# A change to a kernel

A Trainium2 kernel in raw Bass. Each change is traced through the code before it is run; then its result is given, and at the end why.

## The inputs

From the reference program:

~~~python
kernel_name = 'mk_dlrm_tower_d1_rec_r8_0c9b43'
~~~

The reference program's inputs, by name, type and shape:

~~~text
dense_ctx: float32 [512, 16]
ids: int32 [512, 32]
tbl_0: float32 [12500, 64]
tbl_1: float32 [12500, 64]
tbl_2: float32 [1250, 64]
tbl_3: float32 [12500, 64]
tbl_4: float32 [1250, 64]
tbl_5: float32 [1250, 64]
tbl_6: float32 [12500, 64]
tbl_7: float32 [1250, 64]
tbl_8: float32 [125000, 64]
tbl_9: float32 [1250, 64]
tbl_10: float32 [1000, 64]
tbl_11: float32 [1000, 64]
tbl_12: float32 [12500, 64]
tbl_13: float32 [1250, 64]
tbl_14: float32 [125000, 64]
tbl_15: float32 [1250, 64]
tbl_16: float32 [125000, 64]
tbl_17: float32 [1000, 64]
tbl_18: float32 [12500, 64]
tbl_19: float32 [12500, 64]
tbl_20: float32 [1250, 64]
tbl_21: float32 [1250, 64]
tbl_22: float32 [1000, 64]
tbl_23: float32 [1250, 64]
tbl_24: float32 [1000, 64]
tbl_25: float32 [1250, 64]
tbl_26: float32 [1250, 64]
tbl_27: float32 [1250, 64]
tbl_28: float32 [1000, 64]
tbl_29: float32 [1000, 64]
tbl_30: float32 [1250, 64]
tbl_31: float32 [1000, 64]
W_top1: float32 [208, 512]
b_top1: float32 [512]
W_top2: float32 [512, 256]
b_top2: float32 [256]
W_top3: float32 [256, 1]
L0_rec_W0: float32 [128, 1024]
L0_rec_b0: float32 [128]
L0_rec_W1: float32 [128, 2048]
L0_rec_b1: float32 [128]
~~~

## The kernel

This version passes the check below.

~~~python
from contextlib import ExitStack
import numpy as np
import concourse.bass as bass
from concourse import mybir
ALU = mybir.AluOpType
ACT = mybir.ActivationFunctionType
AX_X = mybir.AxisListType.X
F32 = mybir.dt.float32
F32R = mybir.dt.float32r
U32 = mybir.dt.uint32
P = 128
F = 32
D = 64
O = 128
H = O // 2
TB = 8
N = TB * D
Q = 4
FQ = F // Q
C0 = 5
C1 = H * F // P
NBUF = 4
PAIR = 2
BANKS = 6
RING = 8
ZRING = 4
LAG = 6
READ0, SUM0, COPY0 = 6, 7, 7
READ1, SUM1 = 6, 7
INDEX_SLOT, GATHER_SLOTS, HI_SLOT, LO_SLOT =  1, (2, 4), 10, 11
ORDER1 = [(n % Q) * (C1 // Q) + n // Q for n in range(C1)]
SLOTS = [
    (0, [4], "vector", 5), (0, [0, 1], "pool", 2), (1, ORDER1[0:2], "pool", 0), (1, ORDER1[2:4], "vector", 2),
    (0, [2, 3], "pool", 4), (1, ORDER1[4:5], "pool", 1), (1, ORDER1[5:6], "vector", 3),
    (1, ORDER1[6:8], "vector", 4), (1, ORDER1[8:10], "pool", 0), (1, ORDER1[10:12], "vector", 2),
    (1, ORDER1[12:14], "pool", 4), (1, ORDER1[14:16], "pool", 0),
]
S = len(SLOTS)
FIRST0, LAST0, FIRST1, LAST1 = 0, 4, 2, S - 1
POOL_SLOTS = [s for s in range(S) if SLOTS[s][2] == "pool"]
def rounds(total, most):
    short = -total % most
    full = (total - short * (most - 1)) // most
    assert full * most + short * (most - 1) == total and full >= 0
    return [b for r in range(full + short) for b in range(most if r < full else most - 1)]
PART_BUFFERS = rounds(NBUF * S, RING)
Z_BUFFERS = rounds(NBUF * len(POOL_SLOTS), ZRING)
def banks_of(s):
    return range(SLOTS[s][3], SLOTS[s][3] + len(SLOTS[s][1]))
def slots_of(i, tiles):
    return [s for s in range(S) if (i > 0 if SLOTS[s][0] else i < tiles)]
def constants():
    row_f = np.full(P, -1)
    for q in range(Q):
        for part in range(2):
            for m in range(FQ):
                row_f[q * 32 + part * FQ + m] = q * FQ + m
    sel0 = np.zeros((P, C0, P), np.float32)
    for k in range(C0):
        for g in range(4):
            for i in range(F):
                shift = 16 if k == 4 else 4 * k + g
                sel0[row_f == (i + shift) % F, k, g * F + i] = 1.0
    sel1 = np.zeros((P, C1 // Q, P), np.float32)
    for c in range(C1 // Q):
        for j in range(2):
            sel1[(row_f >= 0) & (row_f % FQ == 2 * c + j), c, j * H:(j + 1) * H] = 1.0
    both = np.concatenate([sel0, sel1, np.eye(P, dtype=np.float32)[:, None, :]], axis=1)
    return np.ascontiguousarray(both.reshape(P, -1))
def dlrm_tower(nc, dense, ids, offsets, table, Wt1, bt1, Wt2, bt2, Wt3, W0, b0, W1, b1, consts, out):
    B, ND = dense.shape
    TILES = B // TB
    BG = B // P
    M1, M2 = Wt1.shape[1], Wt2.shape[1]
    K1, K2 = M1 // P, M2 // P
    NC = C0 + C1 // Q + 1
    GJ = TB * F // P
    x_dram = nc.dram_tensor("x_dram", (F, B, D), F32).ap()
    parts_dram = nc.dram_tensor("parts_dram", (2, F, B, D), F32).ap()
    everything = [(i, s) for i in range(TILES + 1) for s in slots_of(i, TILES)]
    def number(i, model, s, which=("pool", "vector")):
        chosen = [g for g in everything if SLOTS[g[1]][2] in which]
        per = sum(x[2] in which for x in SLOTS)
        at = chosen.index((model, s))
        return i * per + (at - model * per)
    def before(i, model, s, lag):
        at = everything.index((model, s)) - lag
        return at_group(i, model, at) if at >= 0 else None
    def at_group(i, model, at):
        mi, ms = everything[at]
        return i + (mi - model) if mi != model else i, mi, ms
    def last_user(i, model, s, buffer):
        for at in range(everything.index((model, s)) - 1, -1, -1):
            if buffer(*everything[at]) == buffer(model, s):
                return at_group(i, model, at)
        return None
    def last_in_banks(i, model, s):
        banks, found = set(banks_of(s)), []
        for at in range(everything.index((model, s)) - 1, -1, -1):
            if banks & set(banks_of(everything[at][1])):
                banks -= set(banks_of(everything[at][1]))
                found.append(at_group(i, model, at))
        return found
    def part_buffer(model, s):
        return PART_BUFFERS[model % NBUF * S + s]
    def z_buffer(model, s):
        return Z_BUFFERS[model % NBUF * len(POOL_SLOTS) + POOL_SLOTS.index(s)] if s in POOL_SLOTS else None
    with ExitStack() as ctx:
        def sb(name, shape, dt=F32):
            return ctx.enter_context(nc.sbuf_tensor(name, shape, dt))
        def pb(name, shape):
            return ctx.enter_context(nc.psum_tensor(name, shape, F32))
        def sem(name):
            return ctx.enter_context(nc.semaphore(name))
        idx = sb("idx", [P, TILES * GJ], mybir.dt.int32)
        off = sb("off", [P, 1], mybir.dt.int32)
        idx_now = sb("idx_now", [P, GJ], mybir.dt.int32)
        emb = sb("emb", [P, NBUF, GJ, D])
        emb_hi = sb("emb_hi", [P, NBUF, GJ, D], F32R)
        emb_lo = sb("emb_lo", [P, NBUF, GJ, D], F32R)
        const = sb("const", [P, NC, P])
        sel = sb("sel", [P, NC - 1, P], F32R)
        ident = const[:, NC - 1, :]
        w0s = sb("w0s", [P, 20, F])
        w_hi = sb("w_hi", [P, C0 + C1, P], F32R)
        w_lo = sb("w_lo", [P, C0 + C1, P], F32R)
        b0_sb = sb("b0_sb", [P, 1])
        b1_sb = sb("b1_sb", [P, 1])
        x4 = sb("x4", [P, NBUF, N])
        parts = sb("parts", [P, NBUF, N], F32R)
        hid = sb("hid", [P, NBUF, N])
        z = sb("z", [P, ZRING, PAIR, N])
        z_hi = sb("z_hi", [P, RING, PAIR, N], F32R)
        z_lo = sb("z_lo", [P, RING, PAIR, N], F32R)
        z_flat = z[:, :, :, :].rearrange("p b k n -> p (b k n)")
        w0 = z_flat[:, 0:F * F]
        w1 = z_flat[:, F * F:F * F + H * F].rearrange("p (h m) -> p h m", m=F)
        w1s = hid[:, :, :].rearrange("p b n -> p (b n)").rearrange("p (m h) -> p m h", h=H)
        direct1 = sb("direct1", [P, N])
        dense_sb = sb("dense_sb", [P, BG, ND])
        zA = sb("zA", [P, B])
        zB = sb("zB", [P, B])
        wtA = sb("wtA", [P, M1])
        wtB = sb("wtB", [P, M1])
        wt2 = sb("wt2", [P, K1, M2])
        wt3 = sb("wt3", [P, K2])
        bt1_sb = sb("bt1_sb", [P, K1])
        bt2_sb = sb("bt2_sb", [P, K2])
        h1 = z_flat[:, 0:K1 * B].rearrange("p (k b) -> p k b", k=K1)
        h2 = z_flat[:, K1 * B:(K1 + K2) * B].rearrange("p (k b) -> p k b", k=K2)
        y = sb("y", [1, B])
        spread = pb("spread", [P, BANKS, N])
        out0 = pb("out0", [P, N])
        out1 = pb("out1", [P, N])
        mlp3 = spread[0:1, BANKS - 1, :]
        WGROUP = 3
        WGROUPS = (C0 + C1) // WGROUP
        def w_bank(g):
            return spread[:, 2 * (g % 3), 0:WGROUP * P].rearrange("p (c n) -> p c n", n=P)
        def spread_of(s):
            return spread[:, SLOTS[s][3]:SLOTS[s][3] + len(SLOTS[s][1]), :]
        def mlp1(k):
            return spread[:, k, :]
        def mlp2(k):
            return (out0, out1)[k][:, :]
        idx_in = sem("idx_in")
        gathered = [sem(f"gathered{k}") for k in range(NBUF)]
        cut_hi = sem("cut_hi")
        cut_lo = sem("cut_lo")
        stored = [sem(f"stored{k}") for k in range(NBUF)]
        idx_ready = sem("idx_ready")
        idx_copied = sem("idx_copied")
        w_in = sem("w_in")
        c_in = sem("c_in")
        m_in = sem("m_in")
        dense_t_done = sem("dense_t_done")
        hid_done = sem("hid_done")
        zeroed = sem("zeroed")
        parts_zeroed = sem("parts_zeroed")
        sel_done = sem("sel_done")
        w0s_done = sem("w0s_done")
        w1s_done = sem("w1s_done")
        transposed = sem("transposed")
        w_hi_done = sem("w_hi_done")
        w_lo_done = sem("w_lo_done")
        rem_w_done = sem("rem_w_done")
        dense_done = sem("dense_done")
        x_in = [sem(f"x_in{k}") for k in range(NBUF)]
        spread_done = sem("spread_done")
        mult_done = sem("mult_done")
        hi_done = sem("hi_done")
        pool_lo_done = sem("pool_lo_done")
        dve_lo_done = sem("dve_lo_done")
        prod_done = sem("prod_done")
        direct0_done = sem("direct0_done")
        out1_read = sem("out1_read")
        sum0_done = sem("sum0_done")
        sum1_done = sem("sum1_done")
        m1_done = sem("m1_done")
        h1_done = sem("h1_done")
        m2_done = sem("m2_done")
        h2_done = sem("h2_done")
        m3_done = sem("m3_done")
        y_done = sem("y_done")
        y_out = sem("y_out")
        LOADS = 16 * (Q + Q)
        STORES = 16 * 3
        GATHERS = 16 * GJ
        FIRST, LAST = 2, TILES - NBUF - 2
        TURNS = (LAST - FIRST) // NBUF
        assert (LAST - FIRST) % NBUF == 0
        def iterations(eng, body):
            for i in range(FIRST):
                body(i, i)
            with eng.Fori(0, TURNS) as turn:
                for r in range(NBUF):
                    body(turn * NBUF + (FIRST + r), FIRST + NBUF + r)
            for i in range(LAST, TILES + 1):
                body(i, i)
        def after_slot(model, s, slot):
            here = slots_of(model, TILES)
            return s == slot or (slot not in here and s == here[-1])
        def landed(i, model, each):
            first = model % NBUF
            return (i - (first - NBUF)) * (each // NBUF)
        block = ctx.enter_context(nc.Block())
        @block.sync
        def _(sp):
            sp.dma_start(idx[:, :], ids).then_inc(idx_in, 16)
            sp.dma_start(off[:, :], offsets).then_inc(idx_in, 16)
            sp.dma_start(w0, W0).then_inc(w_in, 16)
            sp.dma_start(w1, W1.rearrange("o (h m) -> o h m", m=F)).then_inc(w_in, 16)
            sp.dma_start(const[:, :, :], consts.rearrange("p (n m) -> p n m", m=P)).then_inc(c_in, 16)
            def store(t, model):
                buf, rows = model % NBUF, bass.ds(t * TB, TB)
                sp.wait_ge(cut_lo, t + 1)
                for src, dst in ((emb, x_dram), (emb_hi, parts_dram[0]), (emb_lo, parts_dram[1])):
                    src = src[:, buf, :, :] if src is emb else src[:, buf, :, :].bitcast(F32)
                    sp.dma_start(dst[:, rows, :].rearrange("f (b j) d -> b f (j d)", j=GJ), src.rearrange("p j d -> p (j d)")).then_inc(stored[buf], 16)
            x_cols = x_dram.rearrange("f b d -> f (b d)")
            p_cols = parts_dram.rearrange("r (q m) b d -> q r m (b d)", q=Q)
            def load(t, model):
                buf, cols = model % NBUF, bass.ds(t * N, N)
                sp.wait_ge(stored[buf], landed(t, model, STORES))
                for q in range(Q):
                    sp.dma_start(parts[q * 32:q * 32 + 2 * FQ, buf, :].bitcast(F32), p_cols[q, :, :, cols]).then_inc(x_in[buf], 16)
                for q in range(Q):
                    sp.dma_start(x4[q * 32:q * 32 + F, buf, :], x_cols[:, cols]).then_inc(x_in[buf], 16)
            store(0, 0)
            sp.wait_ge(parts_zeroed, 1)
            for t in range(1, NBUF):
                load(t - 1, t - 1)
                store(t, t)
            def body(i, model):
                if model + NBUF < TILES:
                    store(i + NBUF, model + NBUF)
                if model + NBUF - 1 < TILES:
                    sp.wait_ge(spread_done, number(i, model, slots_of(model, TILES)[-1]) + 1)
                    load(i + (NBUF - 1), model + NBUF - 1)
            iterations(sp, body)
            sp.wait_ge(y_done, 1)
            sp.dma_start(out.rearrange("(a b) n -> a (b n)", a=1), y[:, :]).then_inc(y_out, 16)
            sp.wait_ge(y_out, 16)
        @block.gpsimd
        def _(pool):
            nc.gpsimd.memset(wtA[:, :], 0.0).then_inc(zeroed, 1)
            nc.gpsimd.memset(zA[:, :], 0.0).then_inc(zeroed, 1)
            pool.wait_ge(idx_ready, 1)
            def gather(indices, buf, j):
                pool.indirect_dma_start(
                    emb[:, buf, j, :], None, table,
                    bass.IndirectOffsetOnAxis(ap=indices.bitcast(U32), axis=0),
                ).then_inc(gathered[buf], 16)
            for t in range(NBUF):
                for j in range(GJ):
                    gather(idx[:, t * GJ + j:t * GJ + j + 1], t, j)
            def body(i, model):
                buf = model % NBUF
                for s in slots_of(model, TILES):
                    if s in POOL_SLOTS:
                        pool.wait_ge(hi_done, number(i, model, s) + 1)
                        at, k = part_buffer(model, s), len(SLOTS[s][1])
                        nc.gpsimd.tensor_tensor(z_lo[:, at, 0:k, :], z[:, z_buffer(model, s), 0:k, :],
                                                z_hi[:, at, 0:k, :].bitcast(F32), ALU.subtract).then_inc(pool_lo_done, 1)
                    if model + NBUF < TILES:
                        if s == INDEX_SLOT:
                            pool.wait_ge(gathered[(model - 1) % NBUF], landed(i + (NBUF - 1), model + NBUF - 1, GATHERS))
                            pool.wait_ge(stored[buf], landed(i, model, STORES))
                            nc.gpsimd.tensor_copy(idx_now[:, :], idx[:, bass.ds((i + NBUF) * GJ, GJ)]).then_inc(idx_copied, 1)
                            pool.wait_ge(idx_copied, i + 1)
                        for j in range(GJ):
                            if after_slot(model, s, GATHER_SLOTS[j]):
                                gather(idx_now[:, j:j + 1], buf, j)
            iterations(pool, body)
        @block.scalar
        def _(act):
            act.dma_start(b0_sb[:, :], b0.rearrange("(o a) -> o a", a=1)).then_inc(m_in, 16)
            act.dma_start(b1_sb[:, :], b1.rearrange("(o a) -> o a", a=1)).then_inc(m_in, 16)
            act.dma_start(dense_sb[:, :, :], dense.rearrange("(g p) n -> p g n", p=P)).then_inc(m_in, 16)
            act.wait_ge(zeroed, 2)
            act.dma_start(wtA[0:ND, :], Wt1[3 * H:3 * H + ND, :]).then_inc(m_in, 16)
            act.dma_start(wtA[H:P, :], Wt1[0:H, :]).then_inc(m_in, 16)
            act.dma_start(wtB[:, :], Wt1[H:3 * H, :]).then_inc(m_in, 16)
            act.dma_start(wt2[:, :, :], Wt2.rearrange("(k p) n -> p k n", p=P)).then_inc(m_in, 16)
            act.dma_start(wt3[:, :], Wt3.rearrange("(k p) n -> p (k n)", p=P), allow_slow_non_contiguous=True).then_inc(m_in, 16)
            act.dma_start(bt1_sb[:, :], bt1.rearrange("(k p) -> p k", p=P), allow_slow_non_contiguous=True).then_inc(m_in, 16)
            act.dma_start(bt2_sb[:, :], bt2.rearrange("(k p) -> p k", p=P), allow_slow_non_contiguous=True).then_inc(m_in, 16)
            def cut(t, model):
                buf = model % NBUF
                act.wait_ge(gathered[buf], landed(t, model, GATHERS))
                if model >= NBUF:
                    act.wait_ge(stored[buf], landed(t - NBUF, model - NBUF, STORES))
                nc.scalar.activation(emb_hi[:, buf, :, :], emb[:, buf, :, :], ACT.Copy).then_inc(cut_hi, 1)
            cut(0, 0)
            act.wait_ge(w_in, 32)
            nc.scalar.activation(w1s.rearrange("p m h -> p h m"), w1, ACT.Copy).then_inc(w1s_done, 1)
            act.wait_ge(c_in, 16)
            nc.scalar.activation(sel[:, :, :], const[:, 0:NC - 1, :], ACT.Copy).then_inc(sel_done, 1)
            for g in range(WGROUPS):
                act.wait_ge(transposed, g + 1)
                nc.scalar.activation(w_hi[:, g * WGROUP:(g + 1) * WGROUP, :], w_bank(g), ACT.Copy).then_inc(w_hi_done, 1)
            for t in range(1, NBUF):
                cut(t, t)
            act.wait_ge(m_in, 16 * 10)
            def read0(t, model):
                act.wait_ge(prod_done, number(t, model, LAST0) + 1)
                nc.scalar.activation(hid[:, model % NBUF, :], out0[:, :], ACT.Relu, bias=b0_sb[:, :]).then_inc(direct0_done, 1)
            def copy0(t, model):
                act.wait_ge(sum0_done, t + 1)
                nc.scalar.activation(hid[H:P, model % NBUF, :], out0[0:H, :], ACT.Relu, bias=b0_sb[0:H, :]).then_inc(hid_done, 1)
            def read1(t, model):
                act.wait_ge(prod_done, number(t + 1, model + 1, LAST1) + 1)
                if model > 0:
                    act.wait_ge(sum1_done, t)
                nc.scalar.activation(direct1[:, :], out1[:, :], ACT.Relu, bias=b1_sb[:, :]).then_inc(out1_read, 1)
            def sum1(t, model, row):
                if row == 0:
                    act.wait_ge(out1_read, t + 1)
                cols = direct1[:, row * D:(row + 1) * D]
                done = nc.scalar.activation(cols, cols, ACT.Copy, accum_out=zB[:, bass.ds(t * TB + row, 1)])
                if row == TB - 1:
                    done.then_inc(sum1_done, 1)
            def body(i, model):
                for s in slots_of(model, TILES):
                    k, on_pool = len(SLOTS[s][1]), s in POOL_SLOTS
                    act.wait_ge(mult_done, number(i, model, s) + 1)
                    if (old := last_user(i, model, s, part_buffer)):
                        act.wait_ge(prod_done, number(*old) + 1)
                    src = z[:, z_buffer(model, s), 0:k, :] if on_pool else spread_of(s)
                    nc.scalar.activation(z_hi[:, part_buffer(model, s), 0:k, :], src, ACT.Copy).then_inc(hi_done, 1)
                    if (model, s) == (0, LAST0):
                        read0(i, model)
                        copy0(i, model)
                    for work, last, lag in ((read0, LAST0, READ0), (copy0, LAST0, COPY0), (read1, LAST1, READ1)):
                        t, t_model, t_slot = before(i, model, s, lag) or (0, 0, None)
                        if t_slot == last and t_model > 0:
                            work(*((t, t_model) if last == LAST0 else (t - 1, t_model - 1)))
                    for row in range(TB):
                        t, t_model, t_slot = before(i, model, s, SUM1 + row // 2) or (0, 0, None)
                        if t_slot == LAST1 and t_model > 0:
                            sum1(t - 1, t_model - 1, row)
                    if model + NBUF < TILES and after_slot(model, s, HI_SLOT):
                        cut(i + NBUF, model + NBUF)
            iterations(act, body)
            for row in range(TB):
                if SUM1 + row // 2 > len(slots_of(TILES, TILES)):
                    sum1(TILES - 2, TILES - 2, row)
            read1(TILES - 1, TILES - 1)
            for row in range(TB):
                sum1(TILES - 1, TILES - 1, row)
            for k in range(K1):
                act.wait_ge(m1_done, k + 1)
                nc.scalar.activation(h1[:, k, :], mlp1(k), ACT.Relu, bias=bt1_sb[:, k:k + 1]).then_inc(h1_done, 1)
            for k in range(K2):
                act.wait_ge(m2_done, k + 1)
                nc.scalar.activation(h2[:, k, :], mlp2(k), ACT.Relu, bias=bt2_sb[:, k:k + 1]).then_inc(h2_done, 1)
            act.wait_ge(m3_done, 1)
            nc.scalar.activation(y[:, :], mlp3, ACT.Copy).then_inc(y_done, 1)
        @block.vector
        def _(dve):
            dve.wait_ge(idx_in, 32)
            nc.vector.tensor_tensor(idx[:, :], idx[:, :], off[:, 0:1].broadcast_to([P, TILES * GJ]), ALU.add).then_inc(idx_ready, 1)
            nc.vector.memset(parts[:, :, :].bitcast(F32), 0.0).then_inc(parts_zeroed, 1)
            dve.wait_ge(w_in, 32)
            step = F + 1
            def run(at, n):
                return w0[:, at:at + step * (n - 1) + 1:step]
            nc.vector.tensor_copy(w0s[:, 0, :], run(0, F))
            for s in range(1, F // 2):
                nc.vector.tensor_tensor(w0s[:, s, 0:F - s], run(s, F - s), run(F * s, F - s), ALU.add)
                nc.vector.tensor_tensor(w0s[:, s, F - s:F], run(F * (F - s), s), run(F - s, s), ALU.add)
            for r in range(4):
                nc.vector.tensor_copy(w0s[:, 16 + r, 0:F // 2], run(F // 2, F // 2))
                last = nc.vector.tensor_copy(w0s[:, 16 + r, F // 2:F], run(F * (F // 2), F // 2))
            last.then_inc(w0s_done, 1)
            for g in range(WGROUPS):
                dve.wait_ge(w_hi_done, g + 1)
                part = slice(g * WGROUP, (g + 1) * WGROUP)
                nc.vector.tensor_tensor(w_lo[:, part, :], w_bank(g), w_hi[:, part, :].bitcast(F32), ALU.subtract).then_inc(w_lo_done, 1)
            dve.wait_ge(w_lo_done, WGROUPS)
            for a in (F, 3 * F):
                last = nc.vector.tensor_copy(w_hi[a:a + F, C0 - 1, :], w_lo[a:a + F, C0 - 1, :])
            last.then_inc(rem_w_done, 1)
            dve.wait_ge(zeroed, 2)
            dve.wait_ge(dense_t_done, 1)
            nc.vector.tensor_copy(zA[0:ND, :], out0[0:ND, :]).then_inc(dense_done, 1)
            def cut(t, model):
                buf = model % NBUF
                dve.wait_ge(cut_hi, t + 1)
                nc.vector.tensor_tensor(emb_lo[:, buf, :, :], emb[:, buf, :, :], emb_hi[:, buf, :, :].bitcast(F32),
                                        ALU.subtract).then_inc(cut_lo, 1)
            for t in range(NBUF):
                cut(t, t)
            def low_parts(i, model, s):
                buf, src = part_buffer(model, s), spread_of(s)
                dve.wait_ge(hi_done, number(i, model, s) + 1)
                if SLOTS[s][1] == [C0 - 1]:
                    nc.vector.tensor_tensor(z_hi[H:P, buf, 0, :], src[H:P, 0, :], z_hi[H:P, buf, 0, :].bitcast(F32),
                                            ALU.subtract).then_inc(dve_lo_done, 1)
                else:
                    k = len(SLOTS[s][1])
                    nc.vector.tensor_tensor(z_lo[:, buf, 0:k, :], src, z_hi[:, buf, 0:k, :].bitcast(F32),
                                            ALU.subtract).then_inc(dve_lo_done, 1)
            def sum_over_d(dst, src, i, done):
                nc.vector.tensor_reduce(dst[:, bass.ds(i * TB, TB)], src.rearrange("p (b d) -> p b d", d=D),
                                        AX_X, ALU.add).then_inc(done, 1)
            def sum0(t, model):
                dve.wait_ge(direct0_done, t + 1)
                sum_over_d(zA[H:P, :], hid[H:P, model % NBUF, :], t, sum0_done)
            def body(i, model):
                for s in slots_of(model, TILES):
                    layer, k = SLOTS[s][0], len(SLOTS[s][1])
                    dve.wait_ge(spread_done, number(i, model, s) + 1)
                    if s == FIRST0:
                        dve.wait_ge(x_in[model % NBUF], landed(i, model, LOADS))
                    if s == FIRST1:
                        dve.wait_ge(hid_done, i)
                    dst = spread_of(s)
                    if s in POOL_SLOTS:
                        dst = z[:, z_buffer(model, s), 0:k, :]
                        if (old := last_user(i, model, s, z_buffer)):
                            dve.wait_ge(pool_lo_done, number(*old, ("pool",)) + 1)
                    factor = x4[:, model % NBUF, :] if layer == 0 else hid[:, (model - 1) % NBUF, :]
                    nc.vector.tensor_tensor(dst, spread_of(s),
                                            factor.unsqueeze(1).broadcast_to([P, k, N]), ALU.mult).then_inc(mult_done, 1)
                    old = before(i, model, s, 1)
                    if old and old[2] not in POOL_SLOTS and (model, s) != (1, 0):
                        low_parts(*old)
                    if (model, s) == (0, LAST0) and s not in POOL_SLOTS:
                        low_parts(i, model, s)
                    if (model, s) == (0, LAST0):
                        sum0(i, model)
                    t, t_model, t_slot = before(i, model, s, SUM0) or (0, 0, None)
                    if t_slot == LAST0 and t_model > 0:
                        sum0(t, t_model)
                    if model + NBUF < TILES and after_slot(model, s, LO_SLOT):
                        cut(i + NBUF, model + NBUF)
            iterations(dve, body)
        @block.tensor
        def _(pe):
            pe.wait_ge(c_in, 16)
            pe.wait_ge(w0s_done, 1)
            pe.wait_ge(w1s_done, 1)
            for g in range(WGROUPS):
                if g >= 3:
                    pe.wait_ge(w_lo_done, g - 2)
                for k in range(WGROUP):
                    c = g * WGROUP + k
                    src = w0s[:, 4 * c:4 * c + 4, :] if c < C0 else w1s[:, 2 * (c - C0):2 * (c - C0) + 2, :]
                    last = nc.tensor.transpose(w_bank(g)[:, k, :], src, ident)
                last.then_inc(transposed, 1)
            pe.wait_ge(m_in, 16 * 10)
            for g in range(BG):
                last = nc.tensor.transpose(out0[0:ND, g * P:(g + 1) * P], dense_sb[:, g, :], ident)
            last.then_inc(dense_t_done, 1)
            pe.wait_ge(sel_done, 1)
            pe.wait_ge(rem_w_done, 1)
            pe.wait_ge(dense_done, 1)
            def spread_group(i, model, s):
                layer, chunks, _, _ = SLOTS[s]
                if s == FIRST0:
                    pe.wait_ge(x_in[model % NBUF], landed(i, model, LOADS))
                for old in last_in_banks(i, model, s):
                    if old[2] in POOL_SLOTS:
                        pe.wait_ge(mult_done, number(*old) + 1)
                    else:
                        pe.wait_ge(dve_lo_done, number(*old, ("vector",)) + 1)
                for at, c in enumerate(chunks):
                    if layer == 0:
                        w, x = sel[:, c, :], parts[:, model % NBUF, :]
                    else:
                        q, buf = c // (C1 // Q), (model - 1) % NBUF
                        w, x = sel[32 * q:32 * q + 32, C0 + c % (C1 // Q), :], parts[32 * q:32 * q + 32, buf, :]
                    last = nc.tensor.matmul(spread_of(s)[:, at, :], w, x, start=True, stop=True)
                last.then_inc(spread_done, 1)
            def products(i, model, s):
                layer, chunks, kind, _ = SLOTS[s]
                buf, base, out_bank = part_buffer(model, s), (0, C0)[layer], (out0, out1)[layer]
                if s == FIRST0 and model > 0:
                    pe.wait_ge(hid_done, i)
                if s == FIRST1 and model > 1:
                    pe.wait_ge(out1_read, i - 1)
                pe.wait_ge(pool_lo_done if kind == "pool" else dve_lo_done, number(i, model, s, (kind,)) + 1)
                passes = []
                for at, c in enumerate(chunks):
                    passes.append((w_hi[:, base + c, :], z_hi[:, buf, at, :]))
                    if not (layer == 0 and c == C0 - 1):
                        passes.append((w_lo[:, base + c, :], z_hi[:, buf, at, :]))
                        passes.append((w_hi[:, base + c, :], z_lo[:, buf, at, :]))
                for m, (w, x) in enumerate(passes):
                    last = nc.tensor.matmul(out_bank[:, :], w, x, start=(s in (FIRST0, FIRST1) and m == 0),
                                            stop=(s in (LAST0, LAST1) and m == len(passes) - 1))
                last.then_inc(prod_done, 1)
            def body(i, model):
                for s in slots_of(model, TILES):
                    spread_group(i, model, s)
                    if (old := before(i, model, s, LAG)) and old[1] > 0:
                        products(*old)
                if model == 0:
                    for s in slots_of(model, TILES):
                        products(i, model, s)
            iterations(pe, body)
            for _, s in everything[-LAG:]:
                products(TILES, TILES, s)
            pe.wait_ge(sum0_done, TILES)
            pe.wait_ge(sum1_done, TILES)
            for k in range(K1):
                nc.tensor.matmul(mlp1(k), wtA[:, k * P:(k + 1) * P], zA[:, :], start=True, stop=False)
                nc.tensor.matmul(mlp1(k), wtB[:, k * P:(k + 1) * P], zB[:, :], start=False, stop=True).then_inc(m1_done, 1)
            for j in range(K2):
                for k in range(K1):
                    pe.wait_ge(h1_done, k + 1)
                    last = nc.tensor.matmul(mlp2(j), wt2[:, k, j * P:(j + 1) * P], h1[:, k, :], start=(k == 0), stop=(k == K1 - 1))
                last.then_inc(m2_done, 1)
            for k in range(K2):
                pe.wait_ge(h2_done, k + 1)
                last = nc.tensor.matmul(mlp3, wt3[:, k:k + 1], h2[:, k, :], start=(k == 0), stop=(k == K2 - 1))
            last.then_inc(m3_done, 1)
_WEIGHTS = ["W_top1", "b_top1", "W_top2", "b_top2", "W_top3", "L0_rec_W0", "L0_rec_b0", "L0_rec_W1", "L0_rec_b1"]
def kernel(**inputs):
    import numpy as _np
    import concourse.bacc as _bacc
    from concourse import mybir as _mybir
    from concourse.bass_utils import run_bass_kernel_spmd as _run
    nc = _bacc.Bacc("TRN2", target_bir_lowering=False, num_devices=1)
    arrays = {}
    def give(name, a):
        arrays[f"in_{name}"] = a
        return nc.dram_tensor(f"in_{name}", a.shape, _mybir.dt.from_np(a.dtype), kind="ExternalInput").ap()
    tables = [inputs[f"tbl_{f}"] for f in range(F)]
    starts = _np.cumsum([0] + [t.shape[0] for t in tables])[:F].astype(_np.int32)
    assert sum(t.shape[0] for t in tables) < 2 ** 24
    dense = give("dense_ctx", _np.ascontiguousarray(inputs["dense_ctx"]))
    lists = _np.asarray(inputs["ids"]).reshape(-1, P // F, TB * F // P, F).transpose(1, 3, 0, 2)
    ids = give("ids", _np.ascontiguousarray(lists.reshape(P, -1)))
    offsets = give("offsets", _np.ascontiguousarray(_np.tile(starts, P // F)[:, None]))
    table = give("tables", _np.concatenate(tables, axis=0))
    weights = [give(name, _np.ascontiguousarray(inputs[name])) for name in _WEIGHTS]
    consts = give("constants", constants())
    out = nc.dram_tensor("out", (inputs["ids"].shape[0], 1), _mybir.dt.float32, kind="ExternalOutput").ap()
    dlrm_tower(nc, dense, ids, offsets, table, *weights, consts, out)
    r = _run(nc, [arrays], core_ids=[0])
    return r.results[0]["out"]
~~~

## The check

Each version is built for the chip and then run in the instruction-level simulator with its race detector on. The run must end, and the outputs must be finite and agree with the reference within bounds. A version can fail by a data race, a semaphore race, a deadlock, NaN or inf, wrong values, a read of memory that it has not written, or a refusal by the build. The simulator fills memory that was never written with NaN and refuses most reads of bytes that still belong to an earlier tile. The race detector takes semaphore waits and drains, with what follows from them, as order. Queue order serves between TensorE's matmuls and transposes, except in the row-tile case below; on another engine it does not order a compute instruction's write after an earlier compute instruction's read, whatever the distance. It also counts as data races, when nothing orders them, two engines on one PSUM bank and 32-partition quadrant, reads included; two matmuls from different row tiles of one tiling mode into one bank and quadrant; and two Pool instructions in which different Q7 cores both read or both write the same 16 partitions, the cores being counted from each operand's start partition. A wait on an engine's compute instruction covers its earlier compute instructions. Most reads of SBUF or PSUM bytes last written under another tensor's name are refused, padding included.

## Change 1, to the kernel above

~~~diff
--- before.py
+++ after.py
@@ -27,7 +27,8 @@
 LAG = 6
 READ0, SUM0, COPY0 = 6, 7, 7
 READ1, SUM1 = 6, 7
-INDEX_SLOT, GATHER_SLOTS, HI_SLOT, LO_SLOT =  1, (2, 4), 10, 11
+INDEX_SLOT, GATHER_SLOTS, HI_SLOT, LO_SLOT = 1, (2, 4), 10, 11
+FIRST_CUT_SLOT = 5
 ORDER1 = [(n % Q) * (C1 // Q) + n // Q for n in range(C1)]
 SLOTS = [
     (0, [4], "vector", 5), (0, [0, 1], "pool", 2), (1, ORDER1[0:2], "pool", 0), (1, ORDER1[2:4], "vector", 2),
@@ -101,10 +102,14 @@
                 banks -= set(banks_of(everything[at][1]))
                 found.append(at_group(i, model, at))
         return found
+    def place(model, s, slots):
+        here = [x for x in slots_of(model, TILES) if x in slots]
+        at = here.index(s) + (len(slots) - len(here) if model == 0 else 0)
+        return model % NBUF * len(slots) + at
     def part_buffer(model, s):
-        return PART_BUFFERS[model % NBUF * S + s]
+        return PART_BUFFERS[place(model, s, range(S))]
     def z_buffer(model, s):
-        return Z_BUFFERS[model % NBUF * len(POOL_SLOTS) + POOL_SLOTS.index(s)] if s in POOL_SLOTS else None
+        return Z_BUFFERS[place(model, s, POOL_SLOTS)] if s in POOL_SLOTS else None
     with ExitStack() as ctx:
         def sb(name, shape, dt=F32):
             return ctx.enter_context(nc.sbuf_tensor(name, shape, dt))
@@ -171,7 +176,9 @@
         idx_ready = sem("idx_ready")
         idx_copied = sem("idx_copied")
         w_in = sem("w_in")
+        w1_in = sem("w1_in")
         c_in = sem("c_in")
+        b_in = sem("b_in")
         m_in = sem("m_in")
         dense_t_done = sem("dense_t_done")
         hid_done = sem("hid_done")
@@ -203,7 +210,7 @@
         m3_done = sem("m3_done")
         y_done = sem("y_done")
         y_out = sem("y_out")
-        LOADS = 16 * (Q + Q)
+        LOADS = 16 * (Q + 1)
         STORES = 16 * 3
         GATHERS = 16 * GJ
         FIRST, LAST = 2, TILES - NBUF - 2
@@ -217,9 +224,6 @@
                     body(turn * NBUF + (FIRST + r), FIRST + NBUF + r)
             for i in range(LAST, TILES + 1):
                 body(i, i)
-        def after_slot(model, s, slot):
-            here = slots_of(model, TILES)
-            return s == slot or (slot not in here and s == here[-1])
         def landed(i, model, each):
             first = model % NBUF
             return (i - (first - NBUF)) * (each // NBUF)
@@ -229,14 +233,15 @@
             sp.dma_start(idx[:, :], ids).then_inc(idx_in, 16)
             sp.dma_start(off[:, :], offsets).then_inc(idx_in, 16)
             sp.dma_start(w0, W0).then_inc(w_in, 16)
-            sp.dma_start(w1, W1.rearrange("o (h m) -> o h m", m=F)).then_inc(w_in, 16)
             sp.dma_start(const[:, :, :], consts.rearrange("p (n m) -> p n m", m=P)).then_inc(c_in, 16)
+            sp.dma_start(w1, W1.rearrange("o (h m) -> o h m", m=F)).then_inc(w1_in, 16)
             def store(t, model):
                 buf, rows = model % NBUF, bass.ds(t * TB, TB)
                 sp.wait_ge(cut_lo, t + 1)
                 for src, dst in ((emb, x_dram), (emb_hi, parts_dram[0]), (emb_lo, parts_dram[1])):
                     src = src[:, buf, :, :] if src is emb else src[:, buf, :, :].bitcast(F32)
-                    sp.dma_start(dst[:, rows, :].rearrange("f (b j) d -> b f (j d)", j=GJ), src.rearrange("p j d -> p (j d)")).then_inc(stored[buf], 16)
+                    dst = dst[:, rows, :].rearrange("f (b j) d -> b f (j d)", j=GJ)
+                    sp.dma_start(dst, src.rearrange("p j d -> p (j d)")).then_inc(stored[buf], 16)
             x_cols = x_dram.rearrange("f b d -> f (b d)")
             p_cols = parts_dram.rearrange("r (q m) b d -> q r m (b d)", q=Q)
             def load(t, model):
@@ -244,13 +249,23 @@
                 sp.wait_ge(stored[buf], landed(t, model, STORES))
                 for q in range(Q):
                     sp.dma_start(parts[q * 32:q * 32 + 2 * FQ, buf, :].bitcast(F32), p_cols[q, :, :, cols]).then_inc(x_in[buf], 16)
-                for q in range(Q):
-                    sp.dma_start(x4[q * 32:q * 32 + F, buf, :], x_cols[:, cols]).then_inc(x_in[buf], 16)
+                sp.dma_start(x4[:, buf, :], x_cols[:, cols].unsqueeze(0).broadcast_to([Q, F, N])).then_inc(x_in[buf], 16)
             store(0, 0)
+            store(1, 1)
             sp.wait_ge(parts_zeroed, 1)
-            for t in range(1, NBUF):
-                load(t - 1, t - 1)
-                store(t, t)
+            load(0, 0)
+            load(1, 1)
+            store(2, 2)
+            store(3, 3)
+            load(2, 2)
+            sp.wait_ge(zeroed, 2)
+            sp.dma_start(wtA[0:ND, :], Wt1[3 * H:3 * H + ND, :]).then_inc(m_in, 16)
+            sp.dma_start(wtA[H:P, :], Wt1[0:H, :]).then_inc(m_in, 16)
+            sp.dma_start(wtB[:, :], Wt1[H:3 * H, :]).then_inc(m_in, 16)
+            sp.dma_start(wt2[:, :, :], Wt2.rearrange("(k p) n -> p k n", p=P)).then_inc(m_in, 16)
+            sp.dma_start(wt3[:, :], Wt3.rearrange("(k p) n -> p (k n)", p=P), allow_slow_non_contiguous=True).then_inc(m_in, 16)
+            sp.dma_start(bt1_sb[:, :], bt1.rearrange("(k p) -> p k", p=P), allow_slow_non_contiguous=True).then_inc(m_in, 16)
+            sp.dma_start(bt2_sb[:, :], bt2.rearrange("(k p) -> p k", p=P), allow_slow_non_contiguous=True).then_inc(m_in, 16)
             def body(i, model):
                 if model + NBUF < TILES:
                     store(i + NBUF, model + NBUF)
@@ -289,22 +304,14 @@
                             nc.gpsimd.tensor_copy(idx_now[:, :], idx[:, bass.ds((i + NBUF) * GJ, GJ)]).then_inc(idx_copied, 1)
                             pool.wait_ge(idx_copied, i + 1)
                         for j in range(GJ):
-                            if after_slot(model, s, GATHER_SLOTS[j]):
+                            if s == (GATHER_SLOTS[j] if model else LAST0):
                                 gather(idx_now[:, j:j + 1], buf, j)
             iterations(pool, body)
         @block.scalar
         def _(act):
-            act.dma_start(b0_sb[:, :], b0.rearrange("(o a) -> o a", a=1)).then_inc(m_in, 16)
-            act.dma_start(b1_sb[:, :], b1.rearrange("(o a) -> o a", a=1)).then_inc(m_in, 16)
-            act.dma_start(dense_sb[:, :, :], dense.rearrange("(g p) n -> p g n", p=P)).then_inc(m_in, 16)
-            act.wait_ge(zeroed, 2)
-            act.dma_start(wtA[0:ND, :], Wt1[3 * H:3 * H + ND, :]).then_inc(m_in, 16)
-            act.dma_start(wtA[H:P, :], Wt1[0:H, :]).then_inc(m_in, 16)
-            act.dma_start(wtB[:, :], Wt1[H:3 * H, :]).then_inc(m_in, 16)
-            act.dma_start(wt2[:, :, :], Wt2.rearrange("(k p) n -> p k n", p=P)).then_inc(m_in, 16)
-            act.dma_start(wt3[:, :], Wt3.rearrange("(k p) n -> p (k n)", p=P), allow_slow_non_contiguous=True).then_inc(m_in, 16)
-            act.dma_start(bt1_sb[:, :], bt1.rearrange("(k p) -> p k", p=P), allow_slow_non_contiguous=True).then_inc(m_in, 16)
-            act.dma_start(bt2_sb[:, :], bt2.rearrange("(k p) -> p k", p=P), allow_slow_non_contiguous=True).then_inc(m_in, 16)
+            act.dma_start(b0_sb[:, :], b0.rearrange("(o a) -> o a", a=1)).then_inc(b_in, 16)
+            act.dma_start(b1_sb[:, :], b1.rearrange("(o a) -> o a", a=1)).then_inc(b_in, 16)
+            act.dma_start(dense_sb[:, :, :], dense.rearrange("(g p) n -> p g n", p=P)).then_inc(b_in, 16)
             def cut(t, model):
                 buf = model % NBUF
                 act.wait_ge(gathered[buf], landed(t, model, GATHERS))
@@ -312,16 +319,17 @@
                     act.wait_ge(stored[buf], landed(t - NBUF, model - NBUF, STORES))
                 nc.scalar.activation(emb_hi[:, buf, :, :], emb[:, buf, :, :], ACT.Copy).then_inc(cut_hi, 1)
             cut(0, 0)
-            act.wait_ge(w_in, 32)
-            nc.scalar.activation(w1s.rearrange("p m h -> p h m"), w1, ACT.Copy).then_inc(w1s_done, 1)
+            cut(1, 1)
             act.wait_ge(c_in, 16)
             nc.scalar.activation(sel[:, :, :], const[:, 0:NC - 1, :], ACT.Copy).then_inc(sel_done, 1)
+            act.wait_ge(w1_in, 16)
+            nc.scalar.activation(w1s.rearrange("p m h -> p h m"), w1, ACT.Copy).then_inc(w1s_done, 1)
             for g in range(WGROUPS):
                 act.wait_ge(transposed, g + 1)
                 nc.scalar.activation(w_hi[:, g * WGROUP:(g + 1) * WGROUP, :], w_bank(g), ACT.Copy).then_inc(w_hi_done, 1)
-            for t in range(1, NBUF):
+            for t in range(2, NBUF):
                 cut(t, t)
-            act.wait_ge(m_in, 16 * 10)
+            act.wait_ge(b_in, 16 * 3)
             def read0(t, model):
                 act.wait_ge(prod_done, number(t, model, LAST0) + 1)
                 nc.scalar.activation(hid[:, model % NBUF, :], out0[:, :], ACT.Relu, bias=b0_sb[:, :]).then_inc(direct0_done, 1)
@@ -348,9 +356,11 @@
                         act.wait_ge(prod_done, number(*old) + 1)
                     src = z[:, z_buffer(model, s), 0:k, :] if on_pool else spread_of(s)
                     nc.scalar.activation(z_hi[:, part_buffer(model, s), 0:k, :], src, ACT.Copy).then_inc(hi_done, 1)
-                    if (model, s) == (0, LAST0):
-                        read0(i, model)
-                        copy0(i, model)
+                    if (model, s) == (1, FIRST1 - 1):
+                        read0(0, 0)
+                        copy0(0, 0)
+                    if (model, s) == (1, FIRST_CUT_SLOT):
+                        cut(NBUF, NBUF)
                     for work, last, lag in ((read0, LAST0, READ0), (copy0, LAST0, COPY0), (read1, LAST1, READ1)):
                         t, t_model, t_slot = before(i, model, s, lag) or (0, 0, None)
                         if t_slot == last and t_model > 0:
@@ -359,7 +369,7 @@
                         t, t_model, t_slot = before(i, model, s, SUM1 + row // 2) or (0, 0, None)
                         if t_slot == LAST1 and t_model > 0:
                             sum1(t - 1, t_model - 1, row)
-                    if model + NBUF < TILES and after_slot(model, s, HI_SLOT):
+                    if 0 < model < TILES - NBUF and s == HI_SLOT:
                         cut(i + NBUF, model + NBUF)
             iterations(act, body)
             for row in range(TB):
@@ -368,6 +378,7 @@
             read1(TILES - 1, TILES - 1)
             for row in range(TB):
                 sum1(TILES - 1, TILES - 1, row)
+            act.wait_ge(m_in, 16 * 7)
             for k in range(K1):
                 act.wait_ge(m1_done, k + 1)
                 nc.scalar.activation(h1[:, k, :], mlp1(k), ACT.Relu, bias=bt1_sb[:, k:k + 1]).then_inc(h1_done, 1)
@@ -381,7 +392,7 @@
             dve.wait_ge(idx_in, 32)
             nc.vector.tensor_tensor(idx[:, :], idx[:, :], off[:, 0:1].broadcast_to([P, TILES * GJ]), ALU.add).then_inc(idx_ready, 1)
             nc.vector.memset(parts[:, :, :].bitcast(F32), 0.0).then_inc(parts_zeroed, 1)
-            dve.wait_ge(w_in, 32)
+            dve.wait_ge(w_in, 16)
             step = F + 1
             def run(at, n):
                 return w0[:, at:at + step * (n - 1) + 1:step]
@@ -393,6 +404,13 @@
                 nc.vector.tensor_copy(w0s[:, 16 + r, 0:F // 2], run(F // 2, F // 2))
                 last = nc.vector.tensor_copy(w0s[:, 16 + r, F // 2:F], run(F * (F // 2), F // 2))
             last.then_inc(w0s_done, 1)
+            def cut(t, model):
+                buf = model % NBUF
+                dve.wait_ge(cut_hi, t + 1)
+                nc.vector.tensor_tensor(emb_lo[:, buf, :, :], emb[:, buf, :, :], emb_hi[:, buf, :, :].bitcast(F32),
+                                        ALU.subtract).then_inc(cut_lo, 1)
+            cut(0, 0)
+            cut(1, 1)
             for g in range(WGROUPS):
                 dve.wait_ge(w_hi_done, g + 1)
                 part = slice(g * WGROUP, (g + 1) * WGROUP)
@@ -401,15 +419,7 @@
             for a in (F, 3 * F):
                 last = nc.vector.tensor_copy(w_hi[a:a + F, C0 - 1, :], w_lo[a:a + F, C0 - 1, :])
             last.then_inc(rem_w_done, 1)
-            dve.wait_ge(zeroed, 2)
-            dve.wait_ge(dense_t_done, 1)
-            nc.vector.tensor_copy(zA[0:ND, :], out0[0:ND, :]).then_inc(dense_done, 1)
-            def cut(t, model):
-                buf = model % NBUF
-                dve.wait_ge(cut_hi, t + 1)
-                nc.vector.tensor_tensor(emb_lo[:, buf, :, :], emb[:, buf, :, :], emb_hi[:, buf, :, :].bitcast(F32),
-                                        ALU.subtract).then_inc(cut_lo, 1)
-            for t in range(NBUF):
+            for t in range(2, NBUF):
                 cut(t, t)
             def low_parts(i, model, s):
                 buf, src = part_buffer(model, s), spread_of(s)
@@ -443,39 +453,45 @@
                     factor = x4[:, model % NBUF, :] if layer == 0 else hid[:, (model - 1) % NBUF, :]
                     nc.vector.tensor_tensor(dst, spread_of(s),
                                             factor.unsqueeze(1).broadcast_to([P, k, N]), ALU.mult).then_inc(mult_done, 1)
+                    if (model, s) == (0, LAST0):
+                        dve.wait_ge(zeroed, 2)
+                        dve.wait_ge(dense_t_done, 1)
+                        nc.vector.tensor_copy(zA[0:ND, :], out0[0:ND, :]).then_inc(dense_done, 1)
                     old = before(i, model, s, 1)
                     if old and old[2] not in POOL_SLOTS and (model, s) != (1, 0):
                         low_parts(*old)
                     if (model, s) == (0, LAST0) and s not in POOL_SLOTS:
                         low_parts(i, model, s)
-                    if (model, s) == (0, LAST0):
-                        sum0(i, model)
+                    if (model, s) == (1, FIRST1 - 1):
+                        sum0(0, 0)
+                    if (model, s) == (1, FIRST_CUT_SLOT):
+                        cut(NBUF, NBUF)
                     t, t_model, t_slot = before(i, model, s, SUM0) or (0, 0, None)
                     if t_slot == LAST0 and t_model > 0:
                         sum0(t, t_model)
-                    if model + NBUF < TILES and after_slot(model, s, LO_SLOT):
+                    if 0 < model < TILES - NBUF and s == LO_SLOT:
                         cut(i + NBUF, model + NBUF)
             iterations(dve, body)
         @block.tensor
         def _(pe):
             pe.wait_ge(c_in, 16)
             pe.wait_ge(w0s_done, 1)
-            pe.wait_ge(w1s_done, 1)
             for g in range(WGROUPS):
                 if g >= 3:
                     pe.wait_ge(w_lo_done, g - 2)
+                if g == C0 // WGROUP:
+                    pe.wait_ge(w1s_done, 1)
                 for k in range(WGROUP):
                     c = g * WGROUP + k
                     src = w0s[:, 4 * c:4 * c + 4, :] if c < C0 else w1s[:, 2 * (c - C0):2 * (c - C0) + 2, :]
                     last = nc.tensor.transpose(w_bank(g)[:, k, :], src, ident)
                 last.then_inc(transposed, 1)
-            pe.wait_ge(m_in, 16 * 10)
+            pe.wait_ge(b_in, 16 * 3)
             for g in range(BG):
                 last = nc.tensor.transpose(out0[0:ND, g * P:(g + 1) * P], dense_sb[:, g, :], ident)
             last.then_inc(dense_t_done, 1)
             pe.wait_ge(sel_done, 1)
-            pe.wait_ge(rem_w_done, 1)
-            pe.wait_ge(dense_done, 1)
+            pe.wait_ge(w_lo_done, WGROUPS)
             def spread_group(i, model, s):
                 layer, chunks, _, _ = SLOTS[s]
                 if s == FIRST0:
@@ -516,12 +532,15 @@
                     spread_group(i, model, s)
                     if (old := before(i, model, s, LAG)) and old[1] > 0:
                         products(*old)
-                if model == 0:
-                    for s in slots_of(model, TILES):
-                        products(i, model, s)
+                    if (model, s) == (1, FIRST1 - 1):
+                        pe.wait_ge(rem_w_done, 1)
+                        pe.wait_ge(dense_done, 1)
+                        for s0 in slots_of(0, TILES):
+                            products(0, 0, s0)
             iterations(pe, body)
             for _, s in everything[-LAG:]:
                 products(TILES, TILES, s)
+            pe.wait_ge(m_in, 16 * 7)
             pe.wait_ge(sum0_done, TILES)
             pe.wait_ge(sum1_done, TILES)
             for k in range(K1):
~~~

### Trace

1. The hunks, in order.
 - Constants: `FIRST_CUT_SLOT = 5` is added.
 - `place` renumbers `part_buffer` (8 buffers) and `z_buffer` (4 buffers).
 - Semaphores `w1_in` and `b_in` are added, and `LOADS` becomes 80. `after_slot` is removed.
 - SP: const is issued before w1; `x4` is loaded by one broadcast DMA; stores and loads of tiles 0 to 3 are reordered; seven top-MLP weight DMAs arrive on `m_in`.
 - Pool: the gather condition is rewritten.
 - ACT: `b_in` carries three DMAs, cuts 0 and 1 come early, sel precedes w1s, tile 0's `read0`/`copy0` and `cut(4)` move into model 1, and `m_in` is waited late.
 - DVE: `w_in` 16, early cuts, the dense copy in (0,4), and `sum0(0,0)` and `cut(4)` in model 1.
 - PE: waits on `w1s_done`, `rem_w_done` and `dense_done` come later; model 0's products move after spread (1,1).

2. Sizes. `everything` starts (0,0),(0,1),(0,4), then twelve slots per model. `mlp1` uses one bank with B columns, so B is at most 512. With B = 512, TILES = 64, LAST = 58, TURNS = 14. The pool slots are 1,2,4,5,8,10,11, seven of them.

3. `place` for parts. `rounds(48, 8)` is 0..7 six times. Model 0 gets places 9,10,11, buffers 1,2,3. Model 1 gets 12..23, buffers 4,5,6,7,0,1,2,3 and on. Model 63 ends at 47, buffer 7; model 64 has nine slots at 0..8. The order is strictly cyclic. Does ACT at (1,5), buffer 1, wait for something late? `last_user` gives (0,0), so `prod_done` >= 1, which PE supplies right after spread (1,1). (1,4) uses buffer 0, which has no earlier user. In steady state ACT slot n waits for product n-8, and PE issues that after spread n-2. This closes.

4. `place` for z. Model 0's pool slots [1,4] get places 5,6, buffers 1,2; model 1 starts at 7, buffer 3, then 0. Model 64 gets 0..4 after model 63's 27. `last_user` for (1,4), buffer 1, is (0,1), and DVE waits `pool_lo_done`. Buffers 1 and 2 hold `w1` and buffer 0 holds `w0`. May mult (0,1) overwrite `w1` while ACT reads it? ACT's `w1s_done` is waited by PE before group 1, then `transposed`, `w_hi_done` and DVE's wait order it. DVE's own reads of `w0` precede `w0s_done`, PE waits on that, and DVE later waits on what PE and ACT did. Closed by waits, not by queue order.

5. Setup semaphores. `w_in` has one DMA, waited at 16; `w1_in` likewise. `b_in` has b0, b1, dense: 48, matching `16 * 3`. `m_in` has two wtA, wtB, wt2, wt3, bt1, bt2: seven, matching `16 * 7`. Only the full total is waited, as the Trainium skill's DMA page requires. ACT uses b0/b1 after `b_in`; PE and ACT use the top weights after `m_in`. SP waits `zeroed` 2 before writing wtA over the memset.

6. The `x4` load. The destination is [128,512]; the source is [4,32,512] with a zero step outermost. Partition q*32+f receives row f, as the four old copies did. The skill's DMA page allows a source to repeat. Are differing shapes accepted? The passing store copies [128,128] into [4,32,128], and the parts load copies [2,8,512] into 16 rows, so equal counts in other groupings already build. The destination steps partitions only in dim 0. `landed` uses 80//4 = 20: tile 0 gives 4*20 = 80, tile 4 gives 160, which is five DMAs a tile. The broadcast confines the DMA to few engines, a matter of speed.

7. Setup order. ACT cuts 0,1 wait only on gathers, which need `idx_ready`. DVE cuts 0,1 come after `w0s_done` and before the groups. SP `store(1)` waits `cut_lo` 2, satisfied. `store(2)` waits `cut_lo` 3, after the groups; PE, ACT and DVE finish those without SP, since const and w1 were issued earlier. PE group 0 covers chunks 0..2, all `w0s`; group 1 includes chunk 5, the first `w1s`, and `g == C0 // WGROUP` is 1. The `w1s_done` wait is in place.

8. Spread without `rem_w_done`. PE now waits `w_lo_done` 7, after which no engine reads the `w_bank` PSUM (ACT's reads precede via `w_hi_done`). The rem copies touch only SBUF w_hi and w_lo, read on PE by products alone, and PE waits `rem_w_done` before those. The dense transposes stay in `out0` until DVE copies them in (0,4); `dense_done` is waited before the first `out0` product. `zeroed` is waited before the zA copy and before `sum0`.

9. Tile 0 by hand. PE: spreads (0,0) bank 5, (0,1) banks 2-3, (0,4) banks 4-5. (0,4) waits `dve_lo_done` 1; DVE does that low part at (0,1). Then (1,0) bank 5 waits mult (0,4), and (1,1) waits mult (0,1). Then products wait `pool_lo_done` 1 and 2 and `dve_lo_done` 1. Do the three engines close a cycle in (1,1)? DVE finishes mult (1,1), then `low_parts(1,0)`, then waits `direct0_done` 1. ACT finishes hi (1,1), then `read0` waits `prod_done` 3, supplied by PE without either. `sum0` then frees `copy0`, giving `hid_done` 1, needed by DVE at (1,2). No cycle.

10. Product order. In model 1 lag 6 first reaches model 1 at slot 6, which gives (1,0); slots 3,4,5 reach model 0 and are excluded by `old[1] > 0`. So `prod_done` counts 1,2,3 then 4, matching `number`. (1,0) restarts `out0` after `hid_done` 1, so ACT's reads are over. The lagged `read0`, `copy0` and `sum0` exclude model 0, so none of them is done twice.

11. Cuts. ACT: 0,1,2,3, 4 at (1,5), 5 at (1,10), then i+4 at slot 10 up to model 59, tile 63. DVE has the same order, with 5 at (1,11). Counts stay t+1. Tile 4's gathers are issued by Pool at (0,4), both j, as before; from model 1 at slots 2 and 4. `cut(4,4)` waits `gathered[0]` >= 8*8 = 64 and `stored[0]` >= 48. Both are reachable.

12. Could SP's late `store(4)` starve a load? SP body 0 blocks on `cut_lo` 5 until DVE (1,5), then issues `load(3)`. DVE and PE at (1,5) need only tiles 0 and 1. Body 1 blocks on `cut_lo` 6 until (1,11), then `load(4)` into buffer 0. Model 2 needs `load(2)`, issued in setup, and model 3 needs `load(3)`. The wait on spread (1,11) covers PE's last read of parts buffer 0, and transitively DVE's reads of `x4` buffer 0. No cycle and no race.

13. Semaphore order. `stored[0]` rises again only after `cut_lo` 5, which follows Pool's and ACT's waits at 48. `x_in[0]` rises again only after spread (1,11), past both of its waits at 80. `idx_now` is rewritten in body 1 after `gathered[0]` reaches 64, so the earlier gathers have read it. `hid` buffer 0 as `w1s` is read only by transposes that precede `prod_done` 3.

14. Forecast. No step left a fault open. The riskiest new accesses are the model 0 products on `out0`, moved behind spread (1,1) and closed by `pe.wait_ge(dense_done, 1)`, and the broadcast load, closed by the count of 80. The remaining doubt is the builder's handling of `unsqueeze(0).broadcast_to` on a DRAM pattern. The version is expected to pass.

Verdict before the run: it passes the check (chance of passing: 88 in 100).

### Result

The version passed the check.

## Why change 1 passed

A near version deadlocked:

~~~text
DeadlockException: Deadlock detected!
simulate(): machine quiescent with 49 timeline(s) still parked — deadlock:
  core 0 I-1708: parked on SemWait { wait: SyncWait { sync_type: semaphore, id: 139, ant_name: Some("prod_done"), wait_mode: sem_ge_imm, wait_value: Some(757), wait_reg: None }, receive_overhead_ns: 8 }
  core 0 I-2601: parked on SemWait { wait: SyncWait { sync_type: semaphore, id: 134, ant_name: Some("spread_done"), wait_mode: sem_ge_imm, wait_value: Some(763), wait_reg: None }, receive_overhead_ns: 7 }
[cut]
~~~

From that version to this one (the hunks that bear on the fault; 12 others are left out):

~~~diff
--- before.py
+++ after.py
@@ -102,13 +103,12 @@
                 found.append(at_group(i, model, at))
         return found
-    first = slots_of(0, TILES)
+    def place(model, s, slots):
+        here = [x for x in slots_of(model, TILES) if x in slots]
+        at = here.index(s) + (len(slots) - len(here) if model == 0 else 0)
+        return model % NBUF * len(slots) + at
     def part_buffer(model, s):
-        return PART_BUFFERS[model % NBUF * S + s] if model else PART_BUFFERS[S - len(first) + first.index(s)]
+        return PART_BUFFERS[place(model, s, range(S))]
     def z_buffer(model, s):
-        if s not in POOL_SLOTS:
-            return None
-        of_first = [x for x in first if x in POOL_SLOTS]
-        at = POOL_SLOTS.index(s) if model else len(POOL_SLOTS) - len(of_first) + of_first.index(s)
-        return Z_BUFFERS[model % NBUF * len(POOL_SLOTS) + at]
+        return Z_BUFFERS[place(model, s, POOL_SLOTS)] if s in POOL_SLOTS else None
     with ExitStack() as ctx:
         def sb(name, shape, dt=F32):
@@ -219,11 +228,4 @@
             first = model % NBUF
             return (i - (first - NBUF)) * (each // NBUF)
-        EARLY = (TILES - 2) * TB
-        MLP = [("h1", k) for k in range(K1)] + [("h2", j) for j in range(K2)] + [("y", 0)]
-        assert len(MLP) + 1 < len(slots_of(TILES, TILES))
-        HALVES = (slice(0, EARLY), slice(EARLY, B))
-        def mlp_bank(half, step):
-            rows = 1 if MLP[step][0] == "y" else P
-            return (out0[0:rows, :] if half == 0 else spread[0:rows, step % BANKS, :])[:, HALVES[half]]
         block = ctx.enter_context(nc.Block())
         @block.sync
@@ -367,20 +370,6 @@
                         if t_slot == LAST1 and t_model > 0:
                             sum1(t - 1, t_model - 1, row)
-                    if model == TILES:
-                        at = slots_of(model, TILES).index(s)
-                        if at == 0:
-                            act.wait_ge(m_in, 16 * 7)
-                        if 1 <= at <= len(MLP):
-                            mlp_step(0, at - 1)
                     if 0 < model < TILES - NBUF and s == HI_SLOT:
                         cut(i + NBUF, model + NBUF)
-            def mlp_step(half, step):
-                act.wait_ge(mlp_done, half * len(MLP) + step + 1)
-                (layer, k), src = MLP[step], mlp_bank(half, step)
-                if layer == "y":
-                    nc.scalar.activation(y[:, HALVES[half]], src, ACT.Copy).then_inc(mlp_read, 1)
-                else:
-                    dst, bias = (h1, bt1_sb) if layer == "h1" else (h2, bt2_sb)
-                    nc.scalar.activation(dst[:, k, HALVES[half]], src, ACT.Relu, bias=bias[:, k:k + 1]).then_inc(mlp_read, 1)
             iterations(act, body)
             for row in range(TB):
@@ -532,20 +528,4 @@
                                             stop=(s in (LAST0, LAST1) and m == len(passes) - 1))
                 last.then_inc(prod_done, 1)
-            def mlp_step(half, step):
-                (layer, k), dst, cols = MLP[step], mlp_bank(half, step), HALVES[half]
-                need = {"h1": 0, "h2": K1, "y": K1 + K2}[layer]
-                if half == 0:
-                    need = step
-                if half * len(MLP) + need > 0:
-                    pe.wait_ge(mlp_read, half * len(MLP) + need)
-                if layer == "h1":
-                    terms = [(wt[:, k * P:(k + 1) * P], x[:, cols]) for wt, x in ((wtA, zA), (wtB, zB))]
-                elif layer == "h2":
-                    terms = [(wt2[:, n, k * P:(k + 1) * P], h1[:, n, cols]) for n in range(K1)]
-                else:
-                    terms = [(wt3[:, n:n + 1], h2[:, n, cols]) for n in range(K2)]
-                for n, (w, x) in enumerate(terms):
-                    last = nc.tensor.matmul(dst, w, x, start=(n == 0), stop=(n == len(terms) - 1))
-                last.then_inc(mlp_done, 1)
             def body(i, model):
                 for s in slots_of(model, TILES):
@@ -554,22 +534,26 @@
                         products(*old)
                     if (model, s) == (1, FIRST1 - 1):
+                        pe.wait_ge(rem_w_done, 1)
+                        pe.wait_ge(dense_done, 1)
                         for s0 in slots_of(0, TILES):
                             products(0, 0, s0)
-                    if model == TILES:
-                        at = slots_of(model, TILES).index(s)
-                        if at == 0:
-                            pe.wait_ge(m_in, 16 * 7)
-                            pe.wait_ge(hid_done, TILES)
-                            pe.wait_ge(sum0_done, TILES - 2)
-                            pe.wait_ge(sum1_done, TILES - 2)
-                        if at < len(MLP):
-                            mlp_step(0, at)
             iterations(pe, body)
             for _, s in everything[-LAG:]:
                 products(TILES, TILES, s)
+            pe.wait_ge(m_in, 16 * 7)
             pe.wait_ge(sum0_done, TILES)
             pe.wait_ge(sum1_done, TILES)
-            for step in range(len(MLP)):
-                mlp_step(1, step)
+            for k in range(K1):
+                nc.tensor.matmul(mlp1(k), wtA[:, k * P:(k + 1) * P], zA[:, :], start=True, stop=False)
+                nc.tensor.matmul(mlp1(k), wtB[:, k * P:(k + 1) * P], zB[:, :], start=False, stop=True).then_inc(m1_done, 1)
+            for j in range(K2):
+                for k in range(K1):
+                    pe.wait_ge(h1_done, k + 1)
+                    last = nc.tensor.matmul(mlp2(j), wt2[:, k, j * P:(j + 1) * P], h1[:, k, :], start=(k == 0), stop=(k == K1 - 1))
+                last.then_inc(m2_done, 1)
+            for k in range(K2):
+                pe.wait_ge(h2_done, k + 1)
+                last = nc.tensor.matmul(mlp3, wt3[:, k:k + 1], h2[:, k, :], start=(k == 0), stop=(k == K2 - 1))
+            last.then_inc(m3_done, 1)
 _WEIGHTS = ["W_top1", "b_top1", "W_top2", "b_top2", "W_top3", "L0_rec_W0", "L0_rec_b0", "L0_rec_W1", "L0_rec_b1"]
 def kernel(**inputs):
~~~

The easiest place to break was the tail, where the model index is 64 and only nine slots exist. `return PART_BUFFERS[place(model, s, range(S))]` counts present slots, so each `z_hi`/`z_lo` buffer comes back after exactly eight groups. There (64,5) takes buffer 2, last used by (63,6), and waits `prod_done` 754. PE supplies that after spread (64,2).

The near version indexed by `s`. Its (64,5) took buffer 5, last used by (63,9), which is group 756: hence the parked `prod_done` 757. PE issues that product only after spread (64,6), group 762: hence the parked `spread_done` 763. PE could not get there. After (64,5) it ran `mlp_step(0, 2)`, needing `mlp_read` 2, and ACT gives the second increment only after the (64,5) activation that waits for 757. The message names no engines, so ACT and DVE as the two parked waiters are likely, by those values.

The earlier passing kernel also indexed by `s`; it was protected because its PE has no MLP wait between the spreads. Change 1 has both the even placement and the MLP at the end. The even placement with the interleaved MLP is not run. The rule comes from the code: a wait's producer must be reachable without the waiter.

On a chip. No chip run of this version is shown, and a pass in the simulator leaves that open.

The trace in hindsight. Step 3 decided it: "ACT slot n waits for product n-8, and PE issues that after spread n-2", which recounts correctly at the tail too. Steps 5, 7, 8, 9, 11 and 12 close the moved startup waits and cuts, and their values recount.

Step 2 is false in "then twelve slots per model": models 1 to 63 have twelve, model 64 has nine, as step 3 itself says. Its TILES = 64 was inferred from a bound on B; the parked values 757 and 763 fit it.

Step 13 covers only "hid buffer 0 as w1s"; `w1s` is 2048 elements and fills all four `hid` buffers, though the same transposes close them. The pass settles step 14's doubt about the build of `unsqueeze(0).broadcast_to`, and the broadcast's values in the simulator.

To carry over. When buffer numbering changes or a handshake is added to a software pipeline, recount the reuse distance in the first and last models, which lack some slots. Check that the product a reuse waits for is issued before any wait of PE that the waiting engine meets only after that reuse wait.
